# A change to a kernel

A Trainium2 kernel in raw Bass. Each change is traced through the code before it is run; then its result is given, and at the end why.

## The inputs

From the reference program:

~~~python
kernel_name = 'mk_adj_resnorm_d4_adj_r2_bdc6b2'
~~~

The reference program's inputs, by name, type and shape:

~~~text
x: float32 [128, 128, 256]
adj: float32 [128, 128]
L0_gnn_b: float32 [128]
L1_gnn_weight: float32 [256, 256]
L1_gnn_bias: float32 [256]
L2_gnn_w_qkv: float32 [256, 768]
L2_gnn_w_proj: float32 [256, 256]
L2_gnn_b_proj: float32 [256]
L2_gnn_ln_gamma: float32 [256]
L2_gnn_ln_beta: float32 [256]
L3_gnn_Wq: float32 [256, 256]
L3_gnn_bq: float32 [256]
L3_gnn_Wk: float32 [256, 256]
L3_gnn_bk: float32 [256]
L3_gnn_Wv: float32 [256, 256]
L3_gnn_bv: float32 [256]
L3_gnn_Wo: float32 [256, 256]
L3_gnn_bo: float32 [256]
~~~

## The kernel

This version passes the check below.

~~~python
from contextlib import ExitStack
import concourse.bass as bass
from concourse import mybir
F32 = mybir.dt.float32
F32R = mybir.dt.float32r
ALU = mybir.AluOpType
ACT = mybir.ActivationFunctionType
AX_X = mybir.AxisListType.X
P = 128
PAIR = 2
HEADS = 8
NEG_BIG = -1e30
FAR = 3e38
LN_EPS = 1e-5
LAG = {"L0": 0, "L1": 1, "a": 2, "a_tail": 3, "a_out": 4, "c": 5, "c_tail": 6}
LAST_LAG = 7
USES = [
    ("yT", "L1", 0), ("pv_c", "c_tail", 1), ("xT_c", "c", 0),
    ("q_c", "c", 0), ("k_c", "c", 1), ("proj_c", "c_tail", 0), ("v_c", "c", 1),
    ("h1", "L1", 0),
    ("A0", "L0", 1), ("pv_a", "a_tail", 0), ("xT_a", "a", 1),
    ("q_a", "a", 1), ("k_a", "a", 0), ("proj_a", "a_tail", 1), ("v_a", "a", 0),
]
NAMES = [u for u, _, _ in USES]
def gnn_stack_kernel(nc, x, adj, b0, w1, b1, wqkv2, wp2, bp2, gam2, bet2,
                     wq3, bq3, wk3, bk3, wv3, bv3, wo3, bo3, out):
    B, N, D = x.shape
    HD = D // HEADS
    DC = D // P
    GROUPS = B // PAIR
    SCALE = float(HD) ** -0.5
    PERIOD = 2
    HEAD_TURNS = 4
    assert N == P and HD == 32 and DC == 2 and GROUPS % PERIOD == 0
    x_v = x.rearrange("(g b) m d -> g m b d", b=PAIR)
    out_v = out.rearrange("(g b) m d -> g m b d", b=PAIR)
    with ExitStack() as ctx:
        def sb(name, shape):
            return ctx.enter_context(nc.sbuf_tensor(name, shape, F32))
        def halves(name, shape):
            return tuple(ctx.enter_context(nc.sbuf_tensor(f"{name}_{half}", shape, F32R))
                         for half in ("upper", "lower"))
        def ps(name, shape):
            return ctx.enter_context(nc.psum_tensor(name, shape, F32))
        def sem(name):
            return ctx.enter_context(nc.semaphore(name))
        ident = sb("ident", [P, P])
        adj_sb = sb("adj_sb", [P, N])
        adjT = sb("adjT", [P, N])
        w1_sb = halves("w1", [P, DC, D])
        wqkv_sb = {L: halves(f"wqkv_{L}", [P, DC, 3 * D]) for L in "ac"}
        wo_sb = {L: halves(f"wo_{L}", [P, DC, D]) for L in "ac"}
        b0_col = sb("b0_col", [P, 1])
        bq_col = sb("bq_col", [P, DC])
        bk_col = sb("bk_col", [P, DC])
        bv_col = sb("bv_col", [P, DC])
        bv_wide = sb("bv_wide", [P, DC, P])
        b1_row = sb("b1_row", [P, D])
        bp2_row = sb("bp2_row", [P, D])
        gam_row = sb("gam_row", [P, D])
        bet_row = sb("bet_row", [P, D])
        bo_row = sb("bo_row", [P, D])
        neg_half = sb("neg_half", [P, PAIR])
        ones = sb("ones", [P, P])
        bias = {"a": sb("bias_a", [P, N]), "c": sb("bias_c", [P, N])}
        x0 = sb("x0", [P, 2, PAIR, D])
        t0 = sb("t0", [P, PAIR, D])
        mx0 = sb("mx0", [P, PAIR])
        r0 = sb("r0", [P, PAIR])
        x1 = sb("x1", [P, 2, PAIR, D])
        x1b = sb("x1b", [P, PAIR, D])
        yT = halves("yT", [P, PAIR, DC, N])
        h1 = sb("h1_sb", [P, PAIR, D])
        x2 = sb("x2", [P, 2, PAIR, D])
        x2b = sb("x2b", [P, 2, PAIR, D])
        o_sb = sb("o_sb", [P, PAIR, D])
        ox = sb("ox", [P, PAIR, D])
        w_ln = sb("w_ln", [P, PAIR, D])
        h2 = sb("h2", [P, PAIR, D])
        x3 = sb("x3", [P, 2, PAIR, D])
        x3b = sb("x3b", [P, 2, PAIR, D])
        h3 = sb("h3", [P, PAIR, D])
        out_sb = sb("out_sb", [P, 2, PAIR, D])
        xin = {"a": x2, "c": x3}
        xT, qT, kT, v, nt, E, nmax, esum, rinv = ({} for _ in range(9))
        for L in "ac":
            xT[L] = halves(f"xT_{L}", [P, DC, PAIR * N])
            qT[L] = sb(f"qT_{L}_sb", [P, DC, PAIR * N])
            kT[L] = sb(f"kT_{L}_sb", [P, DC, PAIR * N])
            v[L] = sb(f"v_{L}_sb", [P, PAIR, D])
            nt[L] = sb(f"nt_{L}_sb", [P, PAIR, HEADS, N])
            E[L] = sb(f"E_{L}_sb", [P, PAIR, HEADS, N])
            nmax[L] = sb(f"nmax_{L}", [P, PAIR, HEADS])
            esum[L] = sb(f"esum_{L}", [P, PAIR, HEADS])
            rinv[L] = sb(f"rinv_{L}", [P, PAIR, HEADS])
        pT = [[sb(f"pT_sb{u}{b}", [P, 4, N]) for b in range(PAIR)] for u in range(2)]
        oT = halves("oT", [P, PAIR, DC, N])
        SPLIT = {"xT_a": xT["a"], "xT_c": xT["c"], "yT": yT, "pv_a": oT, "pv_c": oT}
        gate = sb("gate", [P, 1])
        gate_m = sb("gate_m", [P, 4])
        NORMS = ("n0", "n1", "ni", "no", "nc")
        st = {n: sb(f"st_{n}", [P, PAIR, 6]) for n in NORMS}
        mv = {n: sb(f"mv_{n}", [P, PAIR, 2]) for n in NORMS}
        ve = {n: sb(f"ve_{n}", [P, PAIR]) for n in NORMS}
        rstd = {n: sb(f"rstd_{n}", [P, PAIR]) for n in NORMS}
        S = ps("S", [P, 4, 512])
        PT = [ps(f"PT{c}", [P, 4, N]) for c in range(2)]
        GB = [ps(f"GB{k}", [P, 512]) for k in range(2)]
        s_adj = sem("adj_loaded")
        s_b0 = sem("b0_loaded")
        s_small = sem("small_constants_loaded")
        s_ident = sem("ident_made")
        s_ones = sem("ones_made")
        s_half = sem("neg_half_made")
        s_setup = sem("setup_vector")
        s_adjT = sem("adjT_done")
        s_adjTc = sem("adjT_copied")
        s_bvwo = sem("bvwo_done")
        s_ready = sem("constants_ready")
        x_loaded = [sem(f"x_loaded{p}") for p in range(2)]
        stored = [sem(f"stored{p}") for p in range(2)]
        done = {u: sem(f"{u}_done") for u in NAMES}
        drained = {u: sem(f"{u}_drained") for u in NAMES}
        upper_made = {u: sem(f"{u}_upper") for u in SPLIT}
        s_wcopied = sem("weight_upper")
        s_wsplit = sem("weight_split")
        s_whole = [sem(f"weight_loaded{n}") for n in range(7)]
        r0_made = sem("r0_made")
        mx0_made = sem("mx0_made")
        t0_made = sem("t0_made")
        x1_made = sem("x1_made")
        x1b_made = sem("x1b_made")
        x2_made = sem("x2_made")
        x2b_made = sem("x2b_made")
        ox_made = sem("ox_made")
        w_made = sem("w_made")
        h2_made = sem("h2_made")
        x3_made = sem("x3_made")
        x3b_made = sem("x3b_made")
        out_made = sem("out_made")
        xin_made = {"a": x2_made, "c": x3_made}
        s_done = {L: sem(f"scores_{L}_done") for L in "ac"}
        masked, exped, inverted, normed, pT_done, pT_copied = ({} for _ in range(6))
        for L in "ac":
            masked[L] = sem(f"masked_{L}")
            exped[L] = sem(f"exped_{L}")
            inverted[L] = sem(f"inverted_{L}")
            normed[L] = sem(f"normed_{L}")
            pT_done[L] = [sem(f"pT_{L}_done{c}") for c in range(2)]
            pT_copied[L] = [sem(f"pT_{L}_copied{c}") for c in range(2)]
        stats_made = {n: sem(f"stats_{n}") for n in NORMS}
        aggr_made = {n: sem(f"aggr_{n}") for n in NORMS}
        var_made = {n: sem(f"var_{n}") for n in NORMS}
        rstd_made = {n: sem(f"rstd_{n}") for n in NORMS}
        def runs(stage, rep):
            return 0 <= rep - LAG[stage] < GROUPS
        def engine_program(eng, body):
            for i in range(PERIOD * HEAD_TURNS):
                body(i, i)
            with eng.Fori(HEAD_TURNS, GROUPS // PERIOD) as turn:
                for p in range(PERIOD):
                    body(turn * PERIOD + p, PERIOD * HEAD_TURNS + p)
            for i in range(GROUPS, GROUPS + LAST_LAG):
                body(i, i)
        def unit_head(u, n):
            return n // 2 * 4 + 2 * u + n % 2
        def bank(use):
            return GB[USES[NAMES.index(use)][2]]
        def wait_bank(pe, use, i, rep):
            n = rep * len(USES) + NAMES.index(use)
            for m in range(n - 1, -1, -1):
                before, stage, k = USES[m % len(USES)]
                then = m // len(USES)
                if k == USES[NAMES.index(use)][2] and runs(stage, then):
                    pe.wait_ge(drained[before], i - (rep - then) - LAG[stage] + 1)
                    return
        block = ctx.enter_context(nc.Block())
        def columns(pair, n):
            return tuple(w[:, :, n * D:(n + 1) * D] for w in pair)
        def staged(tile, at, n):
            flat = tile[:, :, :, :].rearrange("p b h n -> p (b h n)")
            return flat[:, at:at + DC * n].rearrange("p (c n) -> p c n", c=DC)
        W = DC * D
        wo3_sb = staged(E["c"], W, D)
        BY_UNIT = (wo3, wp2)
        SPLIT_WEIGHTS = [
            (w1, staged(nt["c"], 0, D), w1_sb),
            (wqkv2, staged(nt["a"], 0, 3 * D), wqkv_sb["a"]),
            (wp2, staged(nt["c"], W, D), wo_sb["a"]),
            (wq3, staged(nt["c"], 2 * W, D), columns(wqkv_sb["c"], 0)),
            (wk3, staged(nt["c"], 3 * W, D), columns(wqkv_sb["c"], 1)),
            (wv3, staged(E["c"], 0, D), columns(wqkv_sb["c"], 2)),
            (wo3, wo3_sb, wo_sb["c"]),
        ]
        EVERY_WEIGHT = len(SPLIT_WEIGHTS)
        ROWS = [(b1, b1_row), (bp2, bp2_row), (gam2, gam_row), (bet2, bet_row), (bo3, bo_row)]
        N_SMALL_DMAS = 2 * DC + 2 * DC + len(ROWS)
        def whole_loaded(n):
            return 16 * DC if SPLIT_WEIGHTS[n][0] in BY_UNIT else 16
        @block.sync
        def _(sp):
            sp.dma_start(adj_sb[:, :], adj).then_inc(s_adj, 16)
            sp.dma_start(b0_col[:, :], b0.rearrange("(p o) -> p o", o=1)).then_inc(s_b0, 16)
            def load_weight(n):
                src, whole, _ = SPLIT_WEIGHTS[n]
                if src in BY_UNIT:
                    for c in range(DC):
                        sp.dma_start(whole[c * P // 2:(c + 1) * P // 2, :, :],
                                     src[c * P:(c + 1) * P, :].rearrange("(u p) n -> p u n", p=P // 2)
                                     ).then_inc(s_whole[n], 16)
                else:
                    sp.dma_start(whole, src.rearrange("(c p) n -> p c n", p=P)).then_inc(s_whole[n], 16)
            def load_small():
                for src, dst in ROWS:
                    sp.dma_start(dst[:, :],
                                 src.rearrange("(o n) -> o n", o=1).to_broadcast([P, D])).then_inc(s_small, 16)
                for c in range(DC):
                    for u in range(2):
                        sp.dma_start(bv_col[c * P // 2:(c + 1) * P // 2, u:u + 1],
                                     bv3[(2 * c + u) * P // 2:(2 * c + u + 1) * P // 2]
                                     .rearrange("(p o) -> p o", o=1)).then_inc(s_small, 16)
                for dst, src in ((bq_col, bq3), (bk_col, bk3)):
                    for c in range(DC):
                        sp.dma_start(dst[:, c:c + 1],
                                     src[c * P:(c + 1) * P].rearrange("(p o) -> p o", o=1)).then_inc(s_small, 16)
            def body(i, rep):
                p = rep % 2
                if runs("L0", rep):
                    g = i
                    if rep >= 2:
                        sp.wait_ge(t0_made, 2 * (g - 1))
                    sp.dma_start(x0[:, p, :, :], x_v[g]).then_inc(x_loaded[p], 16)
                if rep == 0:
                    load_weight(0)
                if rep == 1:
                    load_weight(1)
                    load_small()
                    for n in range(2, EVERY_WEIGHT):
                        load_weight(n)
                if 0 <= rep - LAST_LAG < GROUPS:
                    g = i - LAST_LAG
                    sp.wait_ge(out_made, 2 * (g + 1))
                    q = (rep - LAST_LAG) % 2
                    sp.dma_start(out_v[g], out_sb[:, q, :, :]).then_inc(stored[q], 16)
            engine_program(sp, body)
            for p in range(2):
                sp.wait_ge(stored[p], 16 * GROUPS // 2)
        @block.tensor
        def _(pe):
            pe.wait_ge(s_ident, 2)
            pe.wait_ge(s_adj, 16)
            pe.transpose(PT[1][:, 0, :], adj_sb[:, :], ident[:, :]).then_inc(s_adjT, 1)
            pe.wait_ge(s_adjTc, 1)
            def bias_through_projection():
                pe.wait_ge(s_setup, DC)
                pe.wait_ge(s_whole[EVERY_WEIGHT - 1], whole_loaded(EVERY_WEIGHT - 1))
                for c in range(DC):
                    last = pe.matmul(PT[0][:, 0:2, :], bv_wide[:, c, :], wo3_sb[:, c, :],
                                     start=(c == 0), stop=(c == DC - 1))
                last.then_inc(s_bvwo, 1)
            def transpose_input(L, i, rep):
                if not runs(L, rep):
                    return
                g, p = i - LAG[L], (rep - LAG[L]) % 2
                o = bank(f"xT_{L}")
                wait_bank(pe, f"xT_{L}", i, rep)
                pe.wait_ge(xin_made[L], 2 * (g + 1))
                for c in range(DC):
                    for b in range(PAIR):
                        n = c * PAIR + b
                        last = pe.transpose(o[:, n * N:(n + 1) * N], xin[L][:, p, b, c * P:(c + 1) * P],
                                            ident[:, :])
                last.then_inc(done[f"xT_{L}"], 1)
            def queries(L, i, rep):
                project_T("q", 0, L, i, rep)
            def keys(L, i, rep):
                project_T("k", 1, L, i, rep)
            def project_T(what, n, L, i, rep):
                if not runs(L, rep):
                    return
                w = columns(wqkv_sb[L], n)
                o = bank(f"{what}_{L}")
                wait_bank(pe, f"{what}_{L}", i, rep)
                g = i - LAG[L]
                pe.wait_ge(upper_made[f"xT_{L}"], g + 1)
                for m in range(DC):
                    for part, (s, x) in enumerate(((0, 0), (1, 0), (0, 1))):
                        if m == 0 and part == 2:
                            pe.wait_ge(drained[f"xT_{L}"], g + 1)
                        for c in range(DC):
                            last = pe.matmul(o[:, m * PAIR * N:(m + 1) * PAIR * N],
                                             w[s][:, c, m * P:(m + 1) * P], xT[L][x][:, c, :],
                                             start=(part == 0 and c == 0), stop=(part == 2 and c == DC - 1))
                last.then_inc(done[f"{what}_{L}"], 1)
            def rows_product(o, data, w, lower, value):
                for b in range(PAIR):
                    for part, (x, s) in enumerate(((0, 0), (0, 1), (1, 0))):
                        if b == 0 and part == 2:
                            pe.wait_ge(lower, value)
                        for c in range(DC):
                            last = pe.matmul(o[:, b * D:(b + 1) * D], data(x, b, c), w[s][:, c, :],
                                             start=(part == 0 and c == 0), stop=(part == 2 and c == DC - 1))
                return last
            def project_v(L, i, rep):
                if not runs(L, rep):
                    return
                wait_bank(pe, f"v_{L}", i, rep)
                rows_product(bank(f"v_{L}"), lambda x, b, c: xT[L][x][:, c, b * N:(b + 1) * N],
                             columns(wqkv_sb[L], 2), drained[f"xT_{L}"],
                             i - LAG[L] + 1).then_inc(done[f"v_{L}"], 1)
            def scores(L, u, b, stage, i, rep):
                if not runs(stage, rep):
                    return
                g = i - LAG[stage]
                if (u, b) == (0, 0):
                    pe.wait_ge(drained[f"q_{L}"], g + 1)
                    pe.wait_ge(drained[f"k_{L}"], g + 1)
                if b == 0:
                    M, other, back = ("a", "a_tail", 0) if L == "c" else ("c", "c", u)
                    if runs(other, rep - back):
                        pe.wait_ge(masked[M], 2 * (i - back - LAG[other]) + u + 1)
                    elif rep - LAG[stage] >= 1:
                        pe.wait_ge(masked[L], 2 * (g - 1) + u + 1)
                for c in range(DC):
                    for r in (2 * u, 2 * u + 1):
                        rows = slice(32 * r, 32 * r + 32)
                        n = (b * DC + c) * N
                        last = pe.matmul(S[:, r, n:n + N], qT[L][rows, c, b * N:(b + 1) * N],
                                         kT[L][rows, c, b * N:(b + 1) * N], start=True, stop=True)
                if b == 1:
                    last.then_inc(s_done[L], 1)
            def turn(L, u, b, i, rep):
                stage = f"{L}_tail"
                if not runs(stage, rep):
                    return
                g = i - LAG[stage]
                pe.wait_ge(normed[L], 2 * g + u + 1)
                M, back = ("c", 0) if L == "a" else ("a", 1)
                if u == 1:
                    pe.wait_ge(pT_copied[L][b], 2 * g + 1)
                elif runs(f"{M}_tail", rep - back):
                    pe.wait_ge(pT_copied[M][b], 2 * (i - back - LAG[f"{M}_tail"] + 1))
                elif rep - LAG[stage] >= 1:
                    pe.wait_ge(pT_copied[L][b], 2 * g)
                for n in range(4):
                    last = pe.transpose(PT[b][:, n, :], E[L][:, u, 4 * b + n, :], ident[:, :])
                last.then_inc(pT_done[L][b], 1)
            def values(L, u, b, i, rep):
                stage = f"{L}_tail"
                if not runs(stage, rep):
                    return
                g = i - LAG[stage]
                if (u, b) == (0, 0):
                    wait_bank(pe, f"pv_{L}", i, rep)
                    pe.wait_ge(drained[f"v_{L}"], g + 1)
                pe.wait_ge(pT_copied[L][b], 2 * g + u + 1)
                o = bank(f"pv_{L}")
                at = (b * DC + u) * N
                for n in range(4):
                    h = unit_head(u, n)
                    last = pe.matmul(o[32 * n:32 * n + 32, at:at + N], v[L][:, b, h * HD:(h + 1) * HD],
                                     pT[u][b][:, n, :], start=True, stop=True)
                if (u, b) == (1, PAIR - 1):
                    last.then_inc(done[f"pv_{L}"], 1)
            def project_out(L, i, rep):
                stage = f"{L}_tail"
                if not runs(stage, rep):
                    return
                g = i - LAG[stage]
                wait_bank(pe, f"proj_{L}", i, rep)
                pe.wait_ge(upper_made[f"pv_{L}"], g + 1)
                rows_product(bank(f"proj_{L}"), lambda x, b, c: oT[x][:, b, c, :], wo_sb[L],
                             drained[f"pv_{L}"], g + 1).then_inc(done[f"proj_{L}"], 1)
            def l1_neighbours(i, rep):
                if not runs("L1", rep):
                    return
                g, p = i - LAG["L1"], (rep - LAG["L1"]) % 2
                o = bank("yT")
                wait_bank(pe, "yT", i, rep)
                pe.wait_ge(x1_made, 2 * (g + 1))
                for b in range(PAIR):
                    for c in range(DC):
                        n = b * DC + c
                        last = pe.matmul(o[:, n * N:(n + 1) * N], x1[:, p, b, c * P:(c + 1) * P], adjT[:, :],
                                         start=True, stop=True)
                last.then_inc(done["yT"], 1)
            def l1_weight(i, rep):
                if not runs("L1", rep):
                    return
                g = i - LAG["L1"]
                wait_bank(pe, "h1", i, rep)
                pe.wait_ge(upper_made["yT"], g + 1)
                rows_product(bank("h1"), lambda x, b, c: yT[x][:, b, c, :], w1_sb,
                             drained["yT"], g + 1).then_inc(done["h1"], 1)
            def l0_product(i, rep):
                if not runs("L0", rep):
                    return
                p = rep % 2
                o = bank("A0")
                wait_bank(pe, "A0", i, rep)
                loads = (i - p) // 2 + 1 if isinstance(i, int) else None
                pe.wait_ge(x_loaded[p], 16 * loads if loads is not None else (i - p) * 8 + 16)
                pe.matmul(o[:, :], adjT[:, :], x0[:, p, :, :], start=True, stop=True).then_inc(done["A0"], 1)
            def body(i, rep):
                if rep == LAG["L1"]:
                    pe.wait_ge(s_wsplit, 1)
                if rep == LAG["a"]:
                    pe.wait_ge(s_wsplit, 2)
                    bias_through_projection()
                if rep == LAG["a_tail"]:
                    pe.wait_ge(s_ready, 1)
                for L, filler in (("c", l1_neighbours), ("a", l0_product)):
                    turn(L, 0, 0, i, rep)
                    filler(i, rep)
                    turn(L, 0, 1, i, rep)
                    values(L, 0, 0, i, rep)
                    turn(L, 1, 0, i, rep)
                    turn(L, 1, 1, i, rep)
                    values(L, 0, 1, i, rep)
                    transpose_input(L, i, rep)
                    values(L, 1, 0, i, rep)
                    M, stage = ("a", "a_tail") if L == "c" else ("c", "c")
                    values(L, 1, 1, i, rep)
                    scores(M, 1, 0, stage, i, rep)
                    scores(M, 1, 1, stage, i, rep)
                    queries(L, i, rep)
                    keys(L, i, rep)
                    project_out(L, i, rep)
                    project_v(L, i, rep)
                    if L == "c":
                        l1_weight(i, rep)
                    scores(L, 0, 0, L, i, rep)
                    scores(L, 0, 1, L, i, rep)
            engine_program(pe, body)
        @block.scalar
        def _(act):
            def split_weights(first, end):
                for n in range(first, end):
                    _, whole, dst = SPLIT_WEIGHTS[n]
                    act.wait_ge(s_whole[n], whole_loaded(n))
                    act.copy(dst[0][:, :, :], whole).then_inc(s_wcopied, 1)
            split_weights(0, 1)
            def upper_half(use, stage, i, rep):
                if not runs(stage, rep):
                    return
                g = i - LAG[stage]
                act.wait_ge(done[use], g + 1)
                dst = SPLIT[use][0]
                act.copy(dst[:, :, :] if len(dst.shape) == 3 else dst[:, :, :, :],
                         bank(use)[:, :]).then_inc(upper_made[use], 1)
            def drain_q(L, i, rep):
                if not runs(L, rep):
                    return
                g = i - LAG[L]
                o = bank(f"q_{L}")
                act.wait_ge(done[f"q_{L}"], g + 1)
                if L == "a":
                    act.mul(qT[L][:, :, :], o[:, :], SCALE).then_inc(drained["q_a"], 1)
                else:
                    for c in range(DC):
                        last = act.activation(qT[L][:, c, :], o[:, c * PAIR * N:(c + 1) * PAIR * N],
                                              ACT.Identity, scale=SCALE, bias=bq_col[:, c:c + 1])
                    last.then_inc(drained["q_c"], 1)
            def drain_v(L, i, rep):
                if not runs(L, rep):
                    return
                g = i - LAG[L]
                act.wait_ge(done[f"v_{L}"], g + 1)
                act.copy(v[L][:, :, :], bank(f"v_{L}")[:, :]).then_inc(drained[f"v_{L}"], 1)
            def exps(L, u, part, stage, i, rep):
                if not runs(stage, rep):
                    return
                g = i - LAG[stage]
                if part == 0:
                    act.wait_ge(masked[L], 2 * g + u + 1)
                    if rep - LAG[stage] >= 1:
                        for b in range(PAIR):
                            act.wait_ge(pT_done[L][b], 2 * (g - 1) + u + 1)
                        act.wait_ge(inverted[L], 2 * (g - 1) + u + 1)
                for h in range(4 * part, 4 * part + 4):
                    last = act.activation(E[L][:, u, h, :], nt[L][:, u, h, :], ACT.Exp, scale=-1.0,
                                          bias=nmax[L][:, u, h:h + 1], accum_out=esum[L][:, u, h:h + 1])
                if part == 1:
                    last.then_inc(exped[L], 1)
            def drain_pT(L, u, b, i, rep):
                stage = f"{L}_tail"
                if not runs(stage, rep):
                    return
                g = i - LAG[stage]
                act.wait_ge(pT_done[L][b], 2 * g + u + 1)
                act.copy(pT[u][b][:, :, :], PT[b][:, :, :]).then_inc(pT_copied[L][b], 1)
            def add_r0(i, rep):
                if not runs("L0", rep):
                    return
                p = rep % 2
                act.wait_ge(r0_made, i + 1)
                if rep >= 1:
                    act.wait_ge(x1_made, 2 * i)
                for b in range(PAIR):
                    act.activation(t0[:, b, :], x0[:, p, b, :], ACT.Identity,
                                   bias=r0[:, b:b + 1]).then_inc(t0_made, 1)
            def body(i, rep):
                if rep == LAG["a_tail"]:
                    act.wait_ge(s_ready, 1)
                for L in "ca":
                    drain_pT(L, 0, 0, i, rep)
                    drain_pT(L, 0, 1, i, rep)
                    if L == "c":
                        upper_half("yT", "L1", i, rep)
                    drain_pT(L, 1, 0, i, rep)
                    drain_pT(L, 1, 1, i, rep)
                    upper_half(f"xT_{L}", L, i, rep)
                    upper_half(f"pv_{L}", f"{L}_tail", i, rep)
                    if L == "a":
                        add_r0(i, rep)
                    M, stage = ("a", "a_tail") if L == "c" else ("c", "c")
                    exps(M, 0, 0, stage, i, rep)
                    drain_q(L, i, rep)
                    exps(M, 0, 1, stage, i, rep)
                    exps(M, 1, 0, stage, i, rep)
                    exps(M, 1, 1, stage, i, rep)
                    drain_v(L, i, rep)
                if rep == 0:
                    split_weights(1, 3)
                if rep == 1:
                    split_weights(3, EVERY_WEIGHT)
            engine_program(act, body)
        @block.vector
        def _(dve):
            dve.memset(neg_half[:, :], -0.5).then_inc(s_half, 1)
            dve.memset(ones[:, :], 1.0).then_inc(s_ones, 1)
            dve.wait_ge(s_adjT, 1)
            dve.tensor_copy(adjT[:, :], PT[1][:, 0, :]).then_inc(s_adjTc, 1)
            dve.wait_ge(s_b0, 16)
            def split_weights(first, end):
                for n in range(first, end):
                    _, whole, dst = SPLIT_WEIGHTS[n]
                    dve.wait_ge(s_whole[n], whole_loaded(n))
                    dve.wait_ge(s_wcopied, n + 1)
                    dve.tensor_tensor(dst[1][:, :, :], whole,
                                      dst[0][:, :, :].bitcast(F32), ALU.subtract).then_inc(s_wsplit, 1)
            def first_constants():
                dve.wait_ge(s_ones, 1)
                dve.wait_ge(s_small, 16 * N_SMALL_DMAS)
                dve.wait_ge(s_adj, 16)
                for c in range(DC):
                    dve.tensor_scalar(bv_wide[:, c, :], ones[:, :], bv_col[:, c:c + 1], None,
                                      ALU.mult).then_inc(s_setup, 1)
                dve.tensor_scalar(bias["a"][:, :], adj_sb[:, :], 0.0, NEG_BIG, ALU.is_equal,
                                  ALU.mult).then_inc(s_setup, 1)
                dve.tensor_scalar(bias["c"][:, :], adj_sb[:, :], -1.0, 1.0, ALU.mult, ALU.add).then_inc(s_setup, 1)
                dve.tensor_scalar(bq_col[:, :], bq_col[:, :], SCALE, None, ALU.mult).then_inc(s_setup, 1)
                dve.wait_ge(s_setup, DC + 3)
                dve.tensor_scalar(bias["c"][:, :], bias["c"][:, :], -1e9, None, ALU.mult).then_inc(s_setup, 1)
            def last_constants():
                dve.wait_ge(s_bvwo, 1)
                dve.tensor_tensor(bo_row[:, :], PT[0][:, 0:2, :].rearrange("p a n -> p (a n)"), bo_row[:, :],
                                  ALU.add).then_inc(s_setup, 1)
                dve.wait_ge(s_setup, DC + 5)
                dve.wait_ge(s_wsplit, EVERY_WEIGHT)
                dve.memset(gate[:, :], 0.0).then_inc(s_ready, 1)
                dve.wait_ge(s_ready, 1)
            def statistics(norm, src, g):
                for b in range(PAIR):
                    dve.bn_stats(st[norm][:, b, :], src[:, b, :]).then_inc(stats_made[norm], 1)
                dve.wait_ge(stats_made[norm], 2 * (g + 1))
                dve.memset(gate[:, :], 0.0)
                for b in range(PAIR):
                    dve.bn_aggr(mv[norm][:, b, :], st[norm][:, b, :]).then_inc(aggr_made[norm], 1)
                dve.wait_ge(aggr_made[norm], 2 * (g + 1))
                dve.tensor_scalar(ve[norm][:, :], mv[norm][:, :, 1], LN_EPS, None,
                                  ALU.add).then_inc(var_made[norm], 1)
            def normalise(norm, dst, src, g, made):
                dve.wait_ge(rstd_made[norm], g + 1)
                for b in range(PAIR):
                    dve.tensor_scalar(dst[:, b, :], src[:, b, :], mv[norm][:, b, 0:1], rstd[norm][:, b:b + 1],
                                      ALU.subtract, ALU.mult).then_inc(made, 1)
            def lower_half(use, stage, i, rep):
                if not runs(stage, rep):
                    return
                g = i - LAG[stage]
                dve.wait_ge(upper_made[use], g + 1)
                upper, lower = SPLIT[use]
                every = (slice(None),) * len(upper.shape)
                dve.tensor_tensor(lower[every], bank(use)[:, :], upper[every].bitcast(F32),
                                  ALU.subtract).then_inc(drained[use], 1)
            def drain_k(L, i, rep):
                if not runs(L, rep):
                    return
                g = i - LAG[L]
                o = bank(f"k_{L}")
                dve.wait_ge(done[f"k_{L}"], g + 1)
                if L == "a":
                    dve.tensor_copy(kT[L][:, :, :], o[:, :]).then_inc(drained["k_a"], 1)
                else:
                    for c in range(DC):
                        last = dve.tensor_scalar(kT[L][:, c, :], o[:, c * PAIR * N:(c + 1) * PAIR * N],
                                                 bk_col[:, c:c + 1], None, ALU.add)
                    last.then_inc(drained["k_c"], 1)
            def mask(L, u, stage, i, rep):
                if not runs(stage, rep):
                    return
                g = i - LAG[stage]
                dve.wait_ge(s_done[L], 2 * g + u + 1)
                if rep - LAG[stage] >= 1:
                    dve.wait_ge(exped[L], 2 * (g - 1) + u + 1)
                column = "ac".index(L) * 2 + u
                dve.memset(gate_m[:, column:column + 1], 0.0)
                for n in range(HEADS):
                    b, c, r = n // 4, n // 2 % 2, 2 * u + n % 2
                    at = (b * DC + c) * N
                    last = dve.tensor_tensor_reduce(nt[L][:, u, n, :], S[:, r, at:at + N], bias[L][:, :],
                                                    -1.0, FAR, ALU.add, ALU.min, nmax[L][:, u, n:n + 1])
                last.then_inc(masked[L], 1)
            def invert(L, b, stage, i, rep):
                if not runs(stage, rep):
                    return
                g = i - LAG[stage]
                dve.wait_ge(exped[L], 2 * g + b + 1)
                if rep - LAG[stage] >= 1:
                    dve.wait_ge(normed[L], 2 * (g - 1) + b + 1)
                dve.reciprocal(rinv[L][:, b, :], esum[L][:, b, :]).then_inc(inverted[L], 1)
            def l3_residual(i, rep):
                if not runs("c_tail", rep):
                    return
                g, p = i - LAG["c_tail"], (rep - LAG["c_tail"]) % 2
                dve.wait_ge(done["proj_c"], g + 1)
                dve.wait_ge(x3b_made, g + 1)
                if rep - LAG["c_tail"] >= 1:
                    dve.wait_ge(out_made, 2 * g)
                dve.tensor_tensor(h3[:, :, :], bank("proj_c")[:, :], x3b[:, p, :, :],
                                  ALU.add).then_inc(drained["proj_c"], 1)
            def l3_statistics(i, rep):
                if not runs("c_tail", rep):
                    return
                g = i - LAG["c_tail"]
                dve.wait_ge(drained["proj_c"], g + 1)
                statistics("nc", h3, g)
            def l3_out(i, rep):
                if not runs("c_tail", rep):
                    return
                g, p = i - LAG["c_tail"], (rep - LAG["c_tail"]) % 2
                if rep - LAG["c_tail"] >= 2:
                    dve.wait_ge(stored[p], (g - p) * 8)
                normalise("nc", out_sb[:, p, :, :], h3, g, out_made)
            def l1_residual(i, rep):
                if not runs("L1", rep):
                    return
                g = i - LAG["L1"]
                dve.wait_ge(done["h1"], g + 1)
                dve.wait_ge(x1b_made, g + 1)
                if rep - LAG["L1"] >= 1:
                    dve.wait_ge(x2_made, 2 * g)
                dve.tensor_tensor(h1[:, :, :], bank("h1")[:, :], x1b[:, :, :],
                                  ALU.add).then_inc(drained["h1"], 1)
            def l1_statistics(i, rep):
                if not runs("L1", rep):
                    return
                g = i - LAG["L1"]
                dve.wait_ge(drained["h1"], g + 1)
                statistics("n1", h1, g)
            def l1_out(i, rep):
                if not runs("L1", rep):
                    return
                g, p = i - LAG["L1"], (rep - LAG["L1"]) % 2
                if rep - LAG["L1"] >= 2:
                    dve.wait_ge(done["xT_a"], g - 1)
                    dve.wait_ge(x2b_made, g - 1)
                normalise("n1", x2[:, p, :, :], h1, g, x2_made)
            def l0_max(i, rep):
                if not runs("L0", rep):
                    return
                dve.wait_ge(done["A0"], i + 1)
                if rep >= 1:
                    dve.wait_ge(r0_made, i)
                dve.tensor_reduce(mx0[:, :], bank("A0")[:, :].rearrange("p (b n) -> p b n", b=PAIR),
                                  AX_X, ALU.max).then_inc(drained["A0"], 1)
                dve.wait_ge(drained["A0"], i + 1)
                if rep >= 1:
                    dve.wait_ge(t0_made, 2 * i)
                dve.tensor_scalar(r0[:, :], mx0[:, :], b0_col[:, 0:1], 0.0, ALU.add,
                                  ALU.max).then_inc(r0_made, 1)
            def l0_statistics(i, rep):
                if not runs("L0", rep):
                    return
                dve.wait_ge(t0_made, 2 * (i + 1))
                statistics("n0", t0, i)
            def l0_out(i, rep):
                if not runs("L0", rep):
                    return
                p = rep % 2
                if rep >= 2:
                    dve.wait_ge(done["yT"], i - 1)
                    dve.wait_ge(x1b_made, i - 1)
                normalise("n0", x1[:, p, :, :], t0, i, x1_made)
            def l2_bias(i, rep):
                if not runs("a_tail", rep):
                    return
                g = i - LAG["a_tail"]
                dve.wait_ge(done["proj_a"], g + 1)
                if rep - LAG["a_tail"] >= 1:
                    dve.wait_ge(w_made, 2 * g)
                    dve.wait_ge(ox_made, g)
                dve.tensor_tensor(o_sb[:, :, :],
                                  bank("proj_a")[:, :].rearrange("p (b n) -> p b n", b=PAIR),
                                  bp2_row[:, :].unsqueeze(1).to_broadcast([P, PAIR, D]),
                                  ALU.add).then_inc(drained["proj_a"], 1)
            def inner_statistics(i, rep):
                if not runs("a_tail", rep):
                    return
                g = i - LAG["a_tail"]
                dve.wait_ge(drained["proj_a"], g + 1)
                statistics("ni", o_sb, g)
            def l2_scale(i, rep):
                if not runs("a_tail", rep):
                    return
                g = i - LAG["a_tail"]
                dve.wait_ge(aggr_made["ni"], 2 * (g + 1))
                if rep - LAG["a_tail"] >= 1:
                    dve.wait_ge(h2_made, 2 * g)
                for b in range(PAIR):
                    dve.scalar_tensor_tensor(out=w_ln[:, b, :], in0=o_sb[:, b, :], scalar=mv["ni"][:, b, 0:1],
                                             in1=gam_row[:, :], op0=ALU.subtract,
                                             op1=ALU.mult).then_inc(w_made, 1)
            def l2_sum(i, rep):
                if not runs("a_out", rep):
                    return
                g = i - LAG["a_out"]
                dve.wait_ge(w_made, 2 * (g + 1))
                dve.wait_ge(rstd_made["ni"], g + 1)
                dve.wait_ge(ox_made, g + 1)
                if rep - LAG["a_out"] >= 1:
                    dve.wait_ge(x3_made, 2 * g)
                for b in range(PAIR):
                    dve.scalar_tensor_tensor(out=h2[:, b, :], in0=w_ln[:, b, :], scalar=rstd["ni"][:, b:b + 1],
                                             in1=ox[:, b, :], op0=ALU.mult, op1=ALU.add).then_inc(h2_made, 1)
            def outer_statistics(i, rep):
                if not runs("a_out", rep):
                    return
                g = i - LAG["a_out"]
                dve.wait_ge(h2_made, 2 * (g + 1))
                statistics("no", h2, g)
            def l2_out(i, rep):
                if not runs("a_out", rep):
                    return
                g, p = i - LAG["a_out"], (rep - LAG["a_out"]) % 2
                if rep - LAG["a_out"] >= 2:
                    dve.wait_ge(done["xT_c"], g - 1)
                    dve.wait_ge(x3b_made, g - 1)
                normalise("no", x3[:, p, :, :], h2, g, x3_made)
            def body(i, rep):
                lower_half("yT", "L1", i, rep)
                mask("a", 0, "a_tail", i, rep)
                lower_half("xT_c", "c", i, rep)
                lower_half("pv_c", "c_tail", i, rep)
                mask("a", 1, "a_tail", i, rep)
                l2_sum(i, rep)
                drain_k("c", i, rep)
                invert("a", 0, "a_tail", i, rep)
                l3_residual(i, rep)
                outer_statistics(i, rep)
                l1_residual(i, rep)
                invert("a", 1, "a_tail", i, rep)
                l1_statistics(i, rep)
                l3_statistics(i, rep)
                l1_out(i, rep)
                l0_max(i, rep)
                mask("c", 0, "c", i, rep)
                lower_half("xT_a", "a", i, rep)
                lower_half("pv_a", "a_tail", i, rep)
                l0_statistics(i, rep)
                mask("c", 1, "c", i, rep)
                drain_k("a", i, rep)
                l2_out(i, rep)
                invert("c", 0, "c", i, rep)
                l0_out(i, rep)
                l2_bias(i, rep)
                l3_out(i, rep)
                invert("c", 1, "c", i, rep)
                inner_statistics(i, rep)
                l2_scale(i, rep)
                if rep == 0:
                    split_weights(0, 2)
                if rep == 1:
                    first_constants()
                    split_weights(2, EVERY_WEIGHT)
                if rep == 2:
                    last_constants()
            engine_program(dve, body)
        @block.gpsimd
        def _(pool):
            pool.memset(ident[:, :], 0.0).then_inc(s_ident, 1)
            pool.wait_ge(s_ident, 1)
            pool.affine_select(out=ident[:, :], in_=ident[:, :], compare_op=ALU.not_equal, fill=1.0,
                               base=0, pattern=[[-1, P]], channel_multiplier=1).then_inc(s_ident, 1)
            pool.wait_ge(s_half, 1)
            def normalise(L, b, stage, i, rep):
                if not runs(stage, rep):
                    return
                pool.wait_ge(inverted[L], 2 * (i - LAG[stage]) + b + 1)
                pool.tensor_tensor(E[L][:, b, :, :], E[L][:, b, :, :],
                                   rinv[L][:, b, :].unsqueeze(2).to_broadcast([P, HEADS, N]),
                                   ALU.mult).then_inc(normed[L], 1)
            def add_row(dst, src, row):
                return pool.tensor_tensor(dst, src, row[:, :].unsqueeze(1).to_broadcast([P, PAIR, D]), ALU.add)
            def power(norm, stage, i, rep):
                if not runs(stage, rep):
                    return
                g = i - LAG[stage]
                pool.wait_ge(var_made[norm], g + 1)
                pool.tensor_tensor(rstd[norm][:, :], ve[norm][:, :], neg_half[:, :],
                                   ALU.pow).then_inc(rstd_made[norm], 1)
            def add_b1(i, rep):
                if not runs("L1", rep):
                    return
                g, p = i - LAG["L1"], (rep - LAG["L1"]) % 2
                pool.wait_ge(x1_made, 2 * (g + 1))
                if rep - LAG["L1"] >= 1:
                    pool.wait_ge(drained["h1"], g)
                add_row(x1b[:, :, :], x1[:, p, :, :], b1_row).then_inc(x1b_made, 1)
            def add_beta(i, rep):
                if not runs("a", rep):
                    return
                g, p = i - LAG["a"], (rep - LAG["a"]) % 2
                pool.wait_ge(x2_made, 2 * (g + 1))
                if rep - LAG["a"] >= 2:
                    pool.wait_ge(ox_made, g - 1)
                add_row(x2b[:, p, :, :], x2[:, p, :, :], bet_row).then_inc(x2b_made, 1)
            def add_bo(i, rep):
                if not runs("a_out", rep):
                    return
                g, p = i - LAG["a_out"], (rep - LAG["a_out"]) % 2
                pool.wait_ge(x3_made, 2 * (g + 1))
                if rep - LAG["a_out"] >= 2:
                    pool.wait_ge(drained["proj_c"], g - 1)
                add_row(x3b[:, p, :, :], x3[:, p, :, :], bo_row).then_inc(x3b_made, 1)
            def add_o(i, rep):
                if not runs("a_out", rep):
                    return
                g, p = i - LAG["a_out"], (rep - LAG["a_out"]) % 2
                pool.wait_ge(drained["proj_a"], g + 1)
                pool.wait_ge(x2b_made, g + 1)
                if rep - LAG["a_out"] >= 1:
                    pool.wait_ge(h2_made, 2 * g)
                pool.tensor_tensor(ox[:, :, :], o_sb[:, :, :], x2b[:, p, :, :], ALU.add).then_inc(ox_made, 1)
            def body(i, rep):
                if rep == LAG["L1"]:
                    pool.wait_ge(s_small, 16 * N_SMALL_DMAS)
                if rep == LAG["a_tail"]:
                    pool.wait_ge(s_ready, 1)
                power("ni", "a_out", i, rep)
                add_o(i, rep)
                add_b1(i, rep)
                normalise("a", 0, "a_tail", i, rep)
                power("no", "a_out", i, rep)
                normalise("a", 1, "a_tail", i, rep)
                power("n1", "L1", i, rep)
                power("nc", "c_tail", i, rep)
                add_beta(i, rep)
                power("n0", "L0", i, rep)
                normalise("c", 0, "c", i, rep)
                add_bo(i, rep)
                normalise("c", 1, "c", i, rep)
            engine_program(pool, body)
_INS = ['x', 'adj', 'L0_gnn_b', 'L1_gnn_weight', 'L1_gnn_bias', 'L2_gnn_w_qkv', 'L2_gnn_w_proj',
        'L2_gnn_b_proj', 'L2_gnn_ln_gamma', 'L2_gnn_ln_beta', 'L3_gnn_Wq', 'L3_gnn_bq', 'L3_gnn_Wk',
        'L3_gnn_bk', 'L3_gnn_Wv', 'L3_gnn_bv', 'L3_gnn_Wo', 'L3_gnn_bo']
def kernel(**inputs):
    import numpy as _np
    import concourse.bacc as _bacc
    from concourse import mybir as _mybir
    from concourse.bass_utils import run_bass_kernel_spmd as _run
    nc = _bacc.Bacc("TRN2", target_bir_lowering=False, num_devices=1)
    arrays, args = {}, []
    for name in _INS:
        a = _np.ascontiguousarray(inputs[name])
        arrays[f"in_{name}_dram"] = a
        args.append(nc.dram_tensor(f"in_{name}_dram", a.shape, _mybir.dt.from_np(a.dtype), kind="ExternalInput").ap())
    shape = inputs['x'].shape
    args.append(nc.dram_tensor("out_0_dram", shape, _mybir.dt.float32, kind="ExternalOutput").ap())
    gnn_stack_kernel(nc, *args)
    r = _run(nc, [arrays], core_ids=[0])
    return r.results[0]["out_0_dram"]
~~~

## The check

Each version is built for the chip and then run in the instruction-level simulator with its race detector on. The run must end, and the outputs must be finite and agree with the reference within bounds. A version can fail by a data race, a semaphore race, a deadlock, NaN or inf, wrong values, a read of memory that it has not written, or a refusal by the build. The simulator fills memory that was never written with NaN and refuses most reads of bytes that still belong to an earlier tile.

## Change 1, to the kernel above

~~~diff
--- before.py
+++ after.py
@@ -47,6 +47,7 @@
         ident = sb("ident", [P, P])
         adj_sb = sb("adj_sb", [P, N])
         adjT = sb("adjT", [P, N])
+        adjT_h = halves("adjT", [P, N])
         w1_sb = halves("w1", [P, DC, D])
         wqkv_sb = {L: halves(f"wqkv_{L}", [P, DC, 3 * D]) for L in "ac"}
         wo_sb = {L: halves(f"wo_{L}", [P, DC, D]) for L in "ac"}
@@ -64,6 +65,7 @@
         ones = sb("ones", [P, P])
         bias = {"a": sb("bias_a", [P, N]), "c": sb("bias_c", [P, N])}
         x0 = sb("x0", [P, 2, PAIR, D])
+        x0_h = halves("x0", [P, PAIR, D])
         t0 = sb("t0", [P, PAIR, D])
         mx0 = sb("mx0", [P, PAIR])
         r0 = sb("r0", [P, PAIR])
@@ -125,6 +127,8 @@
         s_wcopied = sem("weight_upper")
         s_wsplit = sem("weight_split")
         s_whole = [sem(f"weight_loaded{n}") for n in range(7)]
+        x0_upper = sem("x0_upper_made")
+        x0_split = sem("x0_split")
         r0_made = sem("r0_made")
         mx0_made = sem("mx0_made")
         t0_made = sem("t0_made")
@@ -229,6 +233,7 @@
                     g = i
                     if rep >= 2:
                         sp.wait_ge(t0_made, 2 * (g - 1))
+                        sp.wait_ge(x0_split, g - 1)
                     sp.dma_start(x0[:, p, :, :], x_v[g]).then_inc(x_loaded[p], 16)
                 if rep == 0:
                     load_weight(0)
@@ -250,7 +255,7 @@
             pe.wait_ge(s_ident, 2)
             pe.wait_ge(s_adj, 16)
             pe.transpose(PT[1][:, 0, :], adj_sb[:, :], ident[:, :]).then_inc(s_adjT, 1)
-            pe.wait_ge(s_adjTc, 1)
+            pe.wait_ge(s_adjTc, 3)
             def bias_through_projection():
                 pe.wait_ge(s_setup, DC)
                 pe.wait_ge(s_whole[EVERY_WEIGHT - 1], whole_loaded(EVERY_WEIGHT - 1))
@@ -395,12 +400,12 @@
             def l0_product(i, rep):
                 if not runs("L0", rep):
                     return
-                p = rep % 2
-                o = bank("A0")
                 wait_bank(pe, "A0", i, rep)
-                loads = (i - p) // 2 + 1 if isinstance(i, int) else None
-                pe.wait_ge(x_loaded[p], 16 * loads if loads is not None else (i - p) * 8 + 16)
-                pe.matmul(o[:, :], adjT[:, :], x0[:, p, :, :], start=True, stop=True).then_inc(done["A0"], 1)
+                pe.wait_ge(x0_split, i + 1)
+                for part, (a, x) in enumerate(((0, 0), (0, 1), (1, 0))):
+                    last = pe.matmul(bank("A0")[:, :], adjT_h[a][:, :], x0_h[x][:, :, :],
+                                     start=(part == 0), stop=(part == 2))
+                last.then_inc(done["A0"], 1)
             def body(i, rep):
                 if rep == LAG["L1"]:
                     pe.wait_ge(s_wsplit, 1)
@@ -411,8 +416,11 @@
                     pe.wait_ge(s_ready, 1)
                 for L, filler in (("c", l1_neighbours), ("a", l0_product)):
                     turn(L, 0, 0, i, rep)
-                    filler(i, rep)
+                    if L == "a":
+                        filler(i, rep)
                     turn(L, 0, 1, i, rep)
+                    if L == "c":
+                        filler(i, rep)
                     values(L, 0, 0, i, rep)
                     turn(L, 1, 0, i, rep)
                     turn(L, 1, 1, i, rep)
@@ -531,6 +539,11 @@
             dve.memset(ones[:, :], 1.0).then_inc(s_ones, 1)
             dve.wait_ge(s_adjT, 1)
             dve.tensor_copy(adjT[:, :], PT[1][:, 0, :]).then_inc(s_adjTc, 1)
+            dve.wait_ge(s_adjTc, 1)
+            dve.tensor_copy(adjT_h[0][:, :], adjT[:, :]).then_inc(s_adjTc, 1)
+            dve.wait_ge(s_adjTc, 2)
+            dve.tensor_tensor(adjT_h[1][:, :], adjT[:, :], adjT_h[0][:, :].bitcast(F32),
+                              ALU.subtract).then_inc(s_adjTc, 1)
             dve.wait_ge(s_b0, 16)
             def split_weights(first, end):
                 for n in range(first, end):
@@ -763,8 +776,8 @@
                 invert("a", 1, "a_tail", i, rep)
                 l1_statistics(i, rep)
                 l3_statistics(i, rep)
+                l0_max(i, rep)
                 l1_out(i, rep)
-                l0_max(i, rep)
                 mask("c", 0, "c", i, rep)
                 lower_half("xT_a", "a", i, rep)
                 lower_half("pv_a", "a_tail", i, rep)
@@ -810,6 +823,18 @@
                 pool.wait_ge(var_made[norm], g + 1)
                 pool.tensor_tensor(rstd[norm][:, :], ve[norm][:, :], neg_half[:, :],
                                    ALU.pow).then_inc(rstd_made[norm], 1)
+            def split_x0(i, rep):
+                if not runs("L0", rep):
+                    return
+                p = rep % 2
+                loads = (i - p) // 2 + 1 if isinstance(i, int) else None
+                pool.wait_ge(x_loaded[p], 16 * loads if loads is not None else (i - p) * 8 + 16)
+                if rep >= 1:
+                    pool.wait_ge(done["A0"], i)
+                pool.tensor_copy(x0_h[0][:, :, :], x0[:, p, :, :]).then_inc(x0_upper, 1)
+                pool.wait_ge(x0_upper, i + 1)
+                pool.tensor_tensor(x0_h[1][:, :, :], x0[:, p, :, :], x0_h[0][:, :, :].bitcast(F32),
+                                   ALU.subtract).then_inc(x0_split, 1)
             def add_b1(i, rep):
                 if not runs("L1", rep):
                     return
@@ -851,6 +876,8 @@
                 power("ni", "a_out", i, rep)
                 add_o(i, rep)
                 add_b1(i, rep)
+                add_bo(i, rep)
+                split_x0(i, rep)
                 normalise("a", 0, "a_tail", i, rep)
                 power("no", "a_out", i, rep)
                 normalise("a", 1, "a_tail", i, rep)
@@ -859,7 +886,6 @@
                 add_beta(i, rep)
                 power("n0", "L0", i, rep)
                 normalise("c", 0, "c", i, rep)
-                add_bo(i, rep)
                 normalise("c", 1, "c", i, rep)
             engine_program(pool, body)
 _INS = ['x', 'adj', 'L0_gnn_b', 'L1_gnn_weight', 'L1_gnn_bias', 'L2_gnn_w_qkv', 'L2_gnn_w_proj',
~~~

### Trace

1. The hunks in order.
 - `adjT_h = halves("adjT", [P, N])`: two F32R buffers, `adjT_upper` and `adjT_lower`.
 - `x0_h = halves("x0", [P, PAIR, D])`: two F32R buffers, single-buffered.
 - New semaphores `x0_upper`, `x0_split`.
 - Sync queue: extra `sp.wait_ge(x0_split, g - 1)` before the x0 load from rep 2.
 - Tensor prologue: the wait on `s_adjTc` goes from 1 to 3.
 - `l0_product`: three F32R matmuls into `bank("A0")` (GB1), waiting on `x0_split` instead of `x_loaded`.
 - Tensor body: for L == "c", `l1_neighbours` moves behind `turn(L, 0, 1)`.
 - Vector prologue: two more instructions that split adjT.
 - Vector body: `l0_max` moves ahead of `l1_out`.
 - Pool: new `split_x0`.
 - Pool body: `add_bo` moves from between the two "c" normalises to behind `add_b1`, and `split_x0` follows it.

2. Space and count. SBUF before the change, in bytes per partition, comes to about 161,600: weights 36,864, nt and E 32,768, pT 8,192, the rest mostly 2 to 4 KiB buffers. Growth is 1,024 + 4,096. The total near 166,700 is far below the roughly 208 KiB usable. Semaphores go from about 110 to 112, against the 256 on the core, of which some are reserved. Names: the buffer `x0_upper` and the semaphore `x0_upper_made` differ, and so do `adjT` and `adjT_upper`. No collision.

3. adjT split. The copy to `adjT` raises `s_adjTc` to 1, `dve.wait_ge(s_adjTc, 1)` orders the read, the upper copy raises it to 2, the wait for 2 precedes the subtraction, and that raises it to 3. The tensor queue waits for 3, and `PT[1]` is only read by the first copy. All operands lie in SBUF after that. Both halves have a writer before `l0_product` reads them.

4. The new product. Each matmul writes 512 fp32 columns, one 2 KiB bank, with `start` on part 0 and `stop` on part 2. Terms are upper×upper, upper×lower and lower×upper, the same scheme as `rows_product`. Stationary `adjT_h[a]` is [128,128], moving `x0_h[x]` is [128,2,256]. Legal in shape, and the dropped lower×lower term is tiny.

5. `split_x0` against its neighbours. Rep 0: `x_loaded[0]` ≥ 16, then the copy, `x0_upper` 1, wait 1, subtraction, `x0_split` 1. The tensor queue waits `x0_split` ≥ 1. Rep 1: `done["A0"]` ≥ 1 covers the reads of the single `x0_h` by group 0. The wait on `x0_upper` between copy and subtraction also covers the Pool core-to-core matter, though those reads stay on their own partitions. Rep 2: sync waits `t0_made` ≥ 2 and `x0_split` ≥ 1, both about group 0, before slot 0 is reloaded. In the Fori, `(i - p) * 8 + 16` at i = 8, p = 0 gives 80; loads for groups 0, 2, 4, 6, 8 give 5·16 = 80. Agreement.

6. Could `l0_max` ahead of `l1_out` cause a cycle? `l0_max` needs `done["A0"]` ≥ i + 1, which needs the "c" half of the tensor body. The last of these, `scores("c", 0, …)`, waits on q_c, k_c drains and on `masked["a"]`, all produced by vector instructions that come before `l0_max`. `l1_weight` needs `drained["yT"]`, the first vector item. `project_out("c")` needs `drained["pv_c"]`, also earlier. The "a" half before the filler is only `turn("a", 0, 0)`, needing `normed["a"]`, whose `inverted["a"]` comes earlier on the vector queue. x2 of this rep is needed only by `transpose_input("a")`, behind the filler. By itself this move makes no cycle, provided Pool reaches `split_x0`.

7. Moved `l1_neighbours`. It waits `x1_made` ≥ 2(g + 1), produced at the previous rep by `l0_out`. `turn("c", 0, 1)` ahead of it waits for `normed["c"]` of an earlier rep and `pT_copied`, from scalar's `drain_pT`, which precede `upper_half("yT")`. No dependence points back to yT.

8. Moved `add_bo`: does its wait still have a producer ahead of it? `add_bo` runs in stage `a_out` with g = i − 4 and does `pool.wait_ge(x3_made, 2 * (g + 1))`. `x3_made` is incremented only by `l2_out`, also in stage `a_out` and so for the same g in the same rep, through `normalise("no", x3[:, p, :, :], h2, g, x3_made)`. That routine begins with `dve.wait_ge(rstd_made[norm], g + 1)`. `rstd_made["no"]` is incremented only by Pool's `power("no", "a_out", i, rep)`.

9. The Pool order at rep 4 is now: `power("ni")`, `add_o`, `add_b1`, `add_bo`, `split_x0`, `normalise("a", 0)`, `power("no")`. Previously `power("no")` stood ahead of `add_bo`.
 - Rep 4, g = 0: `add_bo` waits `x3_made` ≥ 2, with the value at 0, since no `l2_out` ran at reps 0 to 3.
 - `l2_out` at rep 4 waits `rstd_made["no"]` ≥ 1, with the value at 0, since `power("no")` has not run in any rep before 4.
 - `power("no")` at rep 4 stands behind `add_bo` on Pool's own queue, and the unmet wait holds it there.
 A closed cycle: Pool `add_bo` → Vector `l2_out` → Pool `power("no")` → Pool `add_bo`.

10. Could another rep's increments open it? `x3_made` has no other producer, and a vector instruction of rep 5 lies behind `l2_out`. The lags are unchanged: `a_out` is 4 in both. Reps 0 to 3 skip `add_bo` through `runs("a_out", rep)`, so those reps go through and the stop falls at rep 4, in the unrolled head.

11. The stop comes even sooner on the vector side. `split_x0` at rep 4 is behind `add_bo`, so `x0_split` stays at 4, `l0_product` waits for 5, and `l0_max`, now before `l2_out` as before, waits `done["A0"]` ≥ 5 for ever. Scalar and sync then starve as well. Both loops go through the same blocked Pool wait.

12. Weighing. The data waits of the split itself hold, no race is seen, and operands look legal. The first fault met on every schedule is the Pool wait in `add_bo` on `x3_made` ≥ 2 at rep 4, placed ahead of the `power("no")` that its producer needs. The forecast is that the run stops in a deadlock before the first output group is stored.

Verdict before the run: it deadlocks (chance of passing: 2 in 100).

### Result

The version deadlocked.

~~~text
DeadlockException: Deadlock detected!
simulate(): machine quiescent with 12 timeline(s) still parked — deadlock:
  Core 0: PE waits for PL, PL waits for DVE, DVE waits for PE.
  The program has branches, so an instruction said to be still to come may never run.
  Core 0: PE is stuck at I-480 (EventSemaphore, just before kernel.py:351): normed_a (Sem179) is 2 and must be >= 3. PL I-5834 (TensorTensor, kernel.py:814) would add 1, but comes 4 instructions after I-5827, where PL is stuck; 17 more instructions would add to it.
  Core 0: PL is stuck at I-5827 (TensorTensor, kernel.py:818): x3_made (Sem171) is 0 and must be >= 2. DVE I-4355 (TensorScalarPtr, kernel.py:589) would add 1, but comes 16 instructions after I-4329, where DVE is stuck; 19 more instructions would add to it.
  Core 0: DVE is stuck at I-4329 (EventSemaphore, just before kernel.py:
~~~

## Trying a fix

Step 9 found it: Pool's stop at `x3_made`, 0 against 2, is the moved `add_bo`; the tensor queue's `normed_a`, 2 against 3, waits behind it. The repair must issue `power("no")` first; the former place between the "c" normalises does, and follows `l2_out`'s order.

~~~diff
--- before.py
+++ after.py
@@ -877,5 +877,4 @@
                 add_o(i, rep)
                 add_b1(i, rep)
-                add_bo(i, rep)
                 split_x0(i, rep)
                 normalise("a", 0, "a_tail", i, rep)
@@ -887,4 +886,5 @@
                 power("n0", "L0", i, rep)
                 normalise("c", 0, "c", i, rep)
+                add_bo(i, rep)
                 normalise("c", 1, "c", i, rep)
             engine_program(pool, body)
~~~

At rep 4 Pool now reaches `split_x0`, both "a" normalises and `power("no")` before it waits for `x3_made`, so `l2_out` can run. `split_x0` waits only for a load and for `done["A0"]` of the previous group. Space and counts stay as in the change. What remains at risk is a fault hidden behind the stop, in the earlier `l0_max` or in the values of Pool's F32R split; the waits around both appear complete. Chance of passing: 90 in 100.

The patched version passed the check.

The run confirms that the stop is gone and that races, values and the build pass; it was not run on a chip. Only `add_bo`'s earlier place is given up. Behind `power("nc", ...)` would serve too; directly behind `power("no", ...)` would not, as `l1_out` needs `power("n1", ...)`. "waits only for a load and for `done["A0"]`" is false: `split_x0` also waits for `x0_upper`, raised by its own copy.

## Why change 1 failed

The deciding rule, that one queue's unmet wait holds everything behind it, follows from the code's in-order programs and the message. Before the change `add_bo` stood behind both "a" normalises, `power("no")` and `power("n1")`, so Pool had issued all that the vector queue needs to reach and run `l2_out`. A chip would hang too (not run): the Trainium skill's page on debugging hangs names unsatisfiable semaphore waits as a cause.

The trace in hindsight. The cause was reached; steps 8 and 9 decided it. The loop in the message closes before `l2_out` is reached: PE waits in `turn("a", 0, 0)` for `normalise("a", 0, ...)`, which stands behind `add_bo`. DVE waits for PE; its line is cut off, and by the code the place is `l0_max`, which needs `done["A0"]`. The loop of step 9 through `power("no")` would hold the run by itself, so with `add_bo` in stage `a_out` and the vector order kept, it has to follow both.

Step 11 is false in "`l0_product` waits for 5". PE never gets there at rep 4; it stops earlier, in `turn("a", 0, 0)`. The value `x0_split` = 4 and the starved `l0_max` are consistent with the message.

Step 6 is false in three details that leave its conclusion standing. `drained["q_c"]` is raised by `drain_q` on the scalar queue, not by a vector instruction. The x2 group that `l1_out` makes in a rep is needed by `transpose_input("a")` only in the next rep, because `LAG["L1"]` is 1 and `LAG["a"]` is 2. Nor is `transpose_input("a")` its only reader: Pool's `add_beta` waits for `x2_made` and reads the same group, also in the next rep.

Recounted and holding: 5,120 bytes of growth, 110 and then 112 semaphores, and 80 for the load at i = 8. The patched version keeps the moves of `l0_max` and `l1_neighbours`, which bears out in the simulator the conclusions of steps 6 and 7 that neither move makes a cycle.

To carry over. When a waiting instruction is moved earlier on an in-order queue, trace the awaited semaphore's producer back and check that nothing it needs, in the same trip, now stands behind the wait on that queue.
